# A change to a kernel

A Trainium2 kernel in raw Bass. Each change is traced through the code before it is run; then its result is given, and at the end why.

## The inputs

From the reference program:

~~~python
kernel_name = 'mk_recurrent_d1_jaxref_r4_6f8e87'
~~~

The reference program's inputs, by name, type and shape:

~~~text
L0_attn_x: float32 [4, 512, 512]
L0_attn_w_qkv: float32 [512, 1536]
L0_attn_w_out: float32 [512, 512]
L0_attn_q_gamma: float32 [32]
L0_attn_k_gamma: float32 [32]
L0_ffn_wq_gate: int32 [1408, 512]
L0_ffn_s_gate: float32 [1408]
L0_ffn_wq_up: int32 [1408, 512]
L0_ffn_s_up: float32 [1408]
L0_ffn_wq_down: int32 [512, 1408]
L0_ffn_s_down: float32 [512]
~~~

## The kernel

This version passes the check below. Parts that the changes do not touch are left out, as marked.

~~~python
from contextlib import ExitStack
import numpy as np
import concourse.bass as bass
from concourse import mybir
ALU = mybir.AluOpType
ACT = mybir.ActivationFunctionType
AX = mybir.AxisListType
F32 = mybir.dt.float32
F32R = mybir.dt.float32r
BF16 = mybir.dt.bfloat16
I32 = mybir.dt.int32
B, N, H = 4, 512, 512
NH = 16
HD = H // NH
P = 128
TB = N // P
KT = H // P
G = 4
HG = NH // G
GC = HG * HD
HID = 1408
MT = HID // P
# ... lines 23 to 39 left out
NW = 2 * P
# ... lines 41 to 45 left out
def wait(eng, sem, value):
    if isinstance(value, int) and value <= 0:
        return
    eng.wait_ge(sem, value)
def wait_slot(eng, sem, n, pos, ring=2):
    value = n - pos if pos < ring - 1 else n - ring + 1
    if isinstance(value, int) and value <= 0:
        return
    eng.wait_ge(sem, value)
def build(nc, x, w_qkv, w_out, q_gamma, k_gamma, w_gu, s_gate, s_up, w_down, s_down,
          cos_tab, sin_tab, ident, mask_w, s_dram, rd_dram, wg_dram, hf_dram, out):
    top = ExitStack()
    with top:
# ... lines 59 to 64 left out
        psum = [top.enter_context(nc.psum_tensor(f"bank{n}", [P, 512], F32)) for n in range(8)]
        QKV_PS, GU_PS, X_PS, W_PS, ST_PS, PV_PS = psum[0], psum[1], psum[2:4], psum[4], psum[5:7], psum[7]
        DN_PS, LATE_PS = psum[0:4], psum[4:8]
        pa = ExitStack()
        sb = tiles(pa)
        wq = sb("wq", [P, G, 2, KT, 3 * GC], F32R)
        wo_h = sb("wo_h", [P, KT, H], F32R)
        wo_l = sb("wo_l", [P, KT, H], F32R)
        spare = sb("spare", [P, MT * NW - TB * H])
        xr = sb("xr", [P, TB, H])
        xnt_h = sb("xnt_h", [P, KT, N], F32R)
        xnt_l = sb("xnt_l", [P, KT, N], F32R)
        with ExitStack() as early:
            stage = tiles(early)("stage", [P, KT * (G * 3 * GC + H)])
        on_h = sb("on_h", [P, G, N], F32R)
        on_l = sb("on_l", [P, G, N], F32R)
# ... lines 81 to 85 left out
        s_sb = sb("s_sb", [P, 2, H])
# ... lines 87 to 120 left out
        sdb = sb("sdb", [P, H])
# ... lines 122 to 125 left out
        wd = sb("wd", [P, MT, H], F32R)
        held_a = sb("held_a", [P, 2 * WG - MT * H])
        ht_l0 = sb("ht_l0", [P, MT, NW], F32R)
        held_k = sb("held_k", [P, WG - MT * NW])
        ht_l1 = sb("ht_l1", [P, MT, NW], F32R)
        held_b = sb("held_b", [P, AT_XR - 3 * WG - MT * NW])
        ht_h0 = sb("ht_h0", [P, MT, NW], F32R)
        ht_h1 = sb("ht_h1", [P, MT, NW], F32R)
        held_c = sb("held_c", [P, AT_CG - AT_XR - 2 * MT * NW])
        ht_l2 = sb("ht_l2", [P, MT, NW], F32R)
        ht_l3 = sb("ht_l3", [P, MT, NW], F32R)
        held_d = sb("held_d", [P, AT_KST - AT_CG - 2 * MT * NW])
        ht_h2 = sb("ht_h2", [P, MT, NW], F32R)
        ht_h3 = sb("ht_h3", [P, MT, NW], F32R)
        held_e = sb("held_e", [P, AT_MX - AT_KST - MT * N])
        xs = sb("xs", [P, TB, 2, H])
        held_f = sb("held_f", [P, AT_GU - AT_MX - 2 * TB * H])
        yt = sb("yt", [P, 2, H])
        gt = sb("gt", [P, 2, H])
        res = sb("res", [P, 2, H])
# ... lines 146 to 148 left out
        wd_raw = sb("wd_raw", [P, MT, H], I32)
        held_g = sb("held_g", [P, 2 * WG - MT * H])
        hf_raw0 = sb("hf_raw0", [P, MT, NW])
        held_l = sb("held_l", [P, WG - MT * NW])
        hf_raw1 = sb("hf_raw1", [P, MT, NW])
        held_h = sb("held_h", [P, AT_CG - 3 * WG - MT * NW])
        hf_raw2 = sb("hf_raw2", [P, MT, NW])
        hf_raw3 = sb("hf_raw3", [P, MT, NW])
        tr.close()
        ht_h, ht_l = (ht_h0, ht_h1, ht_h2, ht_h3), (ht_l0, ht_l1, ht_l2, ht_l3)
        hf_raw = (hf_raw0, hf_raw1, hf_raw2, hf_raw3)
        id_in, c_in = sem("id_in"), sem("c_in")
        w_in = [sem(f"w_in{g}") for g in range(G + 1)]
# ... lines 162 to 175 left out
        wo_full, s_ev = sem("wo_full"), sem("s_ev")
# ... lines 177 to 184 left out
        dn_full, y_ok, g_ok, sgx_ok, res_ok = (sem(n) for n in ("dn_full", "y_ok", "g_ok", "sgx_ok", "res_ok"))
        xs_in = [sem(f"xs_in{t}") for t in range(TB)]
        r_out = [sem("r_out0"), sem("r_out1")]
# ... lines 188 to 191 left out
        LAST = B * G - 1
# ... lines 193 to 198 left out
                   61: ((1, 8, MT), (2, 0, 4)), 62: ((2, 4, 8),), 63: ((2, 8, MT),)}
        LATE_SPLIT = {0: (8,), 1: (9,), 2: (10,), 3: (11,)}
        for b in range(2, B):
            LATE_SPLIT.update({4 * (b - 1) + t: tuple(2 * NC * b + v for v in part)
                               for t, part in ((1, (0, 1, 2)), (2, (3, 4)), (3, (5,)))})
        def halves(c):
            for b in range(B):
                rel = c - 16 * b - FIRST[b]
                if 0 <= rel < len(PER_BEAT[b]):
                    first = HALVES * b + sum(PER_BEAT[b][:rel])
                    return list(range(first, first + PER_BEAT[b][rel]))
            return []
        def half_at(c, index):
            found = halves(c)[index:index + 1]
            return found[0] if found else None
        def there(index, count):
            return not isinstance(index, int) or 0 <= index < count
        SM_A, SM_B, SM_C = [(0,), (0,), (0,), (0, 1)], [(), (1,), (1,), (3,)], [(), (), (2, 3), (4,)]
        SM_T = [(), (), (), (2,)]
        NB = B * G * TB
        def at(c, first):
            d, t = divmod(c - first, 16)
            return (d, t) if t < TB else (0, None)
        def xt_at(c):
            if c < 0:
                return [(0, c + 7)] if 0 <= c + 7 < TB else []
            b, k = c // 16 + 1, c % 16 - 9
# ... lines 226 to 231 stand in the diff
            b, t = r + 1 + c // 16, c % 16 - 4
            t = t if 0 <= t < TB else None
            return (b, t) if there(b, B) else (b, None)
        def sm_count(r, c):
            return SM_UNIT * 4 * r + SM_UNIT * (c // 4) + SM_BASE[c % 4]
        def int_at(q):
            a = q % 2
            return pf[:, a * N:(a + 1) * N] if q < 6 else stage[:, (2 + a) * N:(3 + a) * N]
        def load_x(eng, b, t):
            eng.dma_start(xr[:, t, :], x[b, t * P:(t + 1) * P, :]
                          if isinstance(b, int) else
                          x[bass.ds(b, 1), t * P:(t + 1) * P, :].rearrange("o p d -> (o p) d")
                          ).then_inc(x_in[t], 16)
        @block.sync
        def _(sp):
            def load_w(g):
                cols = slice(g * KT * 3 * GC, (g + 1) * KT * 3 * GC)
                sp.dma_start(stage[:, cols], w_qkv[:, cols]).then_inc(w_in[g], 16)
            load_x(sp, 0, 0)
            load_w(0)
            sp.dma_start(idf[:], ident).then_inc(id_in, 16)
            load_x(sp, 0, 1)
            for dst, src in ((ctab, cos_tab), (stab, sin_tab), (gam[:, 0, :], q_gamma.to_broadcast([P, HD])),
                             (gam[:, 1, :], k_gamma.to_broadcast([P, HD])), (msk_w[:], mask_w)):
                sp.dma_start(dst, src).then_inc(c_in, 16)
            load_x(sp, 0, 2)
            load_w(1)
            load_x(sp, 0, 3)
            for g in range(2, G):
                load_w(g)
            sp.dma_start(stage[:, G * KT * 3 * GC:], w_out).then_inc(w_in[G], 16)
            sp.dma_start(sgu[:, 0, :], s_gate).then_inc(sc_in, 16)
            sp.dma_start(sgu[:, 1, :], s_up).then_inc(sc_in, 16)
            sp.dma_start(sdb[:], s_down.to_broadcast([P, H])).then_inc(sd_in, 16)
            def int_load(q):
                wait(sp, wgc_ok, q - 1)
                if q == 6:
                    sp.wait_ge(w_lo, G + 1)
# ... lines 270 to 295 left out
            def load_hf(v):
                b, a, (m0, m1) = v // (2 * NC), v // NC % 2, CHUNKS[v % NC]
                raw = hf_raw[2 * (b % 2) + a][:, m0:m1, :]
                src = hf_dram[b, m0:m1, :, a * NW:(a + 1) * NW].rearrange("m p n -> p m n")
# ... lines 300 to 311 left out
            def den_in(i):
                sp.wait_ge(rd_ok, i + 1)
                sp.dma_start(rd_dram[0:1, :].rearrange("o (p n) -> (o p) n", n=HG * TB),
                             rd16[:]).then_inc(rd_out, 16)
# ... lines 316 to 328 left out
            def s_store(b, t):
                sp.wait_ge(s_ev, 4 * b + t + 1)
                dst = s_dram[b, t * P:(t + 1) * P, :] if isinstance(b, int) else \
                    s_dram[bass.ds(b, 1), t * P:(t + 1) * P, :].rearrange("o p d -> (o p) d")
                sp.dma_start(dst, s_sb[:, t % 2, :]).then_inc(s_out[t % 2], 16)
            def beat(r, c):
                k = c % 4
                if c % 16 == 12 and there(r + c // 16 + 2, B):
# ... lines 337 to 343 left out
                if k == 3 and there(16 * r + c + 4, NB):
                    m0_out(r, c + 4, (c + 4) // 4 % 2)
                if k == 3 and there(16 * r + c - 1, NB):
                    gather(4 * r + (c - 1) // 4, (c - 1) % 4)
                if k == 0 and c >= 0 and there(16 * r + c + 3, NB):
# ... lines 349 to 351 left out
                if t is not None and there(r + d, B):
                    s_store(r + d, t)
                if k != 3 and there(16 * r + c - 1, NB):
                    i, h = 4 * r + (c - 1) // 4, (c - 1) % 4
                    gather(i, h)
                    if h == HG - 1:
                        den_out(i)
                if k == 1 and there((c - 5) // 4, B * G):
                    den_in((c - 5) // 4)
                next_load(half_at(c, 0))
                hidden_store(half_at(c, 0))
                if k == 1 and there((c - 5) // 4, B * G):
                    den_back((c - 5) // 4)
                if c in LOAD_WD:
                    m = LOAD_WD[c]
                    sp.wait_ge(qkv_full, 52 if m < 6 else 56)
                    load_wd(m)
                for v in LOAD_HF.get(c, ()):
                    if v < 2 * NC:
                        sp.wait_ge(qkv_full, 60 if v < NC else NB)
                    else:
                        sp.wait_ge(tk_full, NB)
                        sp.wait_ge(st_full, NOP * 60)
                    for a in range(2):
                        sp.wait_ge(hf_out[a], 16 * ((MT * (v // (2 * NC) + 1) + 1 - a) // 2))
                    load_hf(v)
            run_beats(sp, beat)
            def load_xs(b, t):
                rows = slice(t * P, (t + 1) * P)
                for a, src in ((0, x), (1, s_dram)):
# ... lines 382 to 401 stand in the diff
                    sp.wait_ge(dn_full, 4 * b)
                    for v in range(2 * NC):
                        load_hf(2 * NC * (b + 1) + v)
                if TB + 1 < n <= 2 * TB + 1:
                    s_store(B - 1, n - TB - 2)
                if n:
                    store(*divmod(n - 1, TB))
                    if n - 1 + TB < B * TB:
                        nb, nt = divmod(n - 1 + TB, TB)
                        if nb == B - 1:
# ... lines 412 to 419 stand in the diff
            pool.wait_ge(ones_ok, 1)
            pool.memset(half[:], -0.5).then_inc(ones_ok, 1)
            pool.memset(sq[:, :, :, HD:HD + 1], HD * RMS_EPS).then_inc(ones_ok, 1)
            pool.memset(va[:, :, :, :, 2 * HD:VW].bitcast(F32), 1.0).then_inc(ones_ok, 1)
            pool.wait_ge(ones_ok, 4)
            def tables():
                pool.wait_ge(c_in, 16 * 5)
                for a in range(2):
                    for t in range(TB):
                        pool.tensor_tensor(cg[:, t, a, :], ctab[:, t, :], gam[:, a, :], ALU.mult).then_inc(tab_ok, 1)
                        for lo, hi in ((0, HD // 2), (HD // 2, 0)):
                            pool.tensor_tensor(sg[:, t, a, lo:lo + HD // 2], stab[:, t, lo:lo + HD // 2],
                                               gam[:, a, hi:hi + HD // 2], ALU.mult).then_inc(tab_ok, 1)
                pool.wait_ge(tab_ok, 2 * TB * 3)
            def gate_scales():
                pool.wait_ge(sc_in, 32)
                pool.tensor_scalar(hsc[:, 0, :], sgu[:, 0, :], 0.5, None, ALU.mult).then_inc(sc_ok, 1)
                pool.wait_ge(sc_ok, 1)
                pool.tensor_tensor(hsc[:, 1, :], hsc[:, 0, :], sgu[:, 1, :], ALU.mult).then_inc(sc_ok, 1)
            def rstd_block(b, t):
                n = 4 * b + t
                pool.wait_ge(ln_v, n + 1)
                pool.tensor_tensor(rstd[:, t % 2, 0:1], ve[:, t % 2, 0:1], half[:, 0:1], ALU.pow).then_inc(ln_r, 1)
            def inv_rms(n, s):
                pool.wait_ge(ss_ok, n + 1)
                pool.tensor_tensor(rr[:, s, :], ss[:, s, :], half[:], ALU.pow).then_inc(rr_ok, 1)
            def rope(n, s, t):
# ... lines 447 to 449 left out
                pool.tensor_tensor(ra[:, 0], qn[:, s], cg[:, t].rearrange("p a (o d) -> p a o d", o=1).to_broadcast(
                    [P, 2, HG, HD]), ALU.mult)
                for lo, hi in ((0, hh), (hh, 0)):
                    op = pool.tensor_tensor(
                        rb[:, 0, :, :, lo:lo + hh], qn[:, s, :, :, hi:hi + hh],
                        sg[:, t, :, lo:lo + hh].rearrange("p a (o d) -> p a o d", o=1).to_broadcast(
                            [P, 2, HG, hh]), ALU.mult)
# ... lines 457 to 461 left out
                    op = pool.affine_select(pp[:, :, a:a + P], pp[:, :, a:a + P], [[0, 2], [1, P]], ALU.is_ge, 0.0,
                                            base=0, channel_multiplier=-1)
                op.then_inc(tri_ok, 1)
            def out_sum(i):
                wait(pool, og_in, 16 * 2 * HG * (i + 1))
                wait(pool, onl_ok, i)
                pool.tensor_tensor(on[:], oh[:], ol[:], ALU.add).then_inc(os_ok, 1)
            def norm(i):
                pool.wait_ge(os_ok, i + 1)
                wait(pool, rb_in, 16 * (i + 1))
                pool.tensor_tensor(on[:], on[:], rdb[:], ALU.mult).then_inc(on_ok, 1)
            def beat(r, c):
                j, k = 16 * r + c, c % 4
                if there(j + 6, NB):
                    inv_rms(j + 6, (c + 6) % 2)
                if there(j, NB):
                    keep_past(j, 0)
                if there(j + 6, NB):
                    rope(j + 6, (c + 6) % 2, (c + 6) % 4)
                if there(j, NB):
                    keep_past(j, 1)
                b, t = ln_at(r, c)
                if t is not None:
                    rstd_block(b, t)
                if c == -7:
                    tables()
                if c == -4:
# ... lines 489 to 498 stand in the diff
        @block.scalar
        def _(act):
            def split_w(g):
                act.wait_ge(w_in[g], 16)
                if g < G:
                    act.activation(wq[:, g, 0].rearrange("p k n -> p (k n)"),
                                   stage[:, g * KT * 3 * GC:(g + 1) * KT * 3 * GC], ACT.Copy).then_inc(w_hi, 1)
                else:
                    act.activation(wo_h[:].rearrange("p k n -> p (k n)"), stage[:, G * KT * 3 * GC:],
                                   ACT.Copy).then_inc(w_hi, 1)
            def xt_high(b, t):
                n = 4 * b + t
                act.wait_ge(xt_full, n + 1)
                if t == 0:
                    wait(act, gu_full, HALVES * b)
                wait(act, qkv_full, 4 * (4 * b - 1) + t + 1)
                act.activation(xnt_h[:, :, t * P:(t + 1) * P], xt_bank(b, t)[:].rearrange("p (k n) -> p k n", k=KT),
                               ACT.Copy).then_inc(xt_hi, 1)
            def square(n, s, v, t):
                act.wait_ge(qkv_full, n + 1)
                wait(act, ss_ok, n - 1)
                act.activation(sq[:, s, :, 0:HD], QKV_PS[:, 0:2 * GC].rearrange("p (h d) -> p h d", d=HD),
                               ACT.Square).then_inc(sq_ok, 1)
                act.activation(va[:, v, t, :, 0:HD],
                               QKV_PS[:, 2 * GC:3 * GC].rearrange("p (h d) -> p h d", d=HD),
                               ACT.Copy).then_inc(vh_ok, 1)
            def t_high(n, s):
# ... lines 526 to 540 left out
            def exps(j, c, e):
                w, tile = ST_W[e], slice(ST_AT[e], ST_AT[e] + ST_W[e])
# ... lines 543 to 560 left out
                act.wait_ge(mt_full, i + 1)
                wait(act, m_in, 16 * i)
                act.activation(mrow[:], W_PS[0:(HG - 1) * TB, 0:P], ACT.Copy, scale=-1.0).then_inc(mt_ok, 1)
            def s_evac(b, t, bank=W_PS):
                n = 4 * b + t
                act.wait_ge(wo_full, n + 1)
                wait(act, s_out[t % 2], 16 * (2 * b + t // 2 + 1))
                act.activation(s_sb[:, t % 2, :], bank[:], ACT.Copy).then_inc(s_ev, 1)
            def gate(qq):
                if qq is None or qq % 2:
                    return
                n = qq // 2
                wait(act, sc_ok, 1)
                act.wait_ge(gu_full, qq + 1)
                wait(act, hf_out[n % 2], 16 * (n // 2))
                act.activation(g2[:, n % 2, :], GU_PS[:], ACT.Tanh,
                               scale=hsc[:, 0, n % MT:n % MT + 1]).then_inc(th_gate, 1)
            def high(v):
                b, a, (m0, m1) = v // (2 * NC), v // NC % 2, CHUNKS[v % NC]
                if v == NC:
                    act.wait_ge(gu_full, HALVES * B)
                    act.wait_ge(qkv_full, NB)
                if v == 2 * NC:
                    act.wait_ge(st_full, NOP * NB)
                if v == 3 * NC:
                    act.wait_ge(pv_ok, NOP * NB)
                if b > 1 and v % (2 * NC) == 0:
                    act.wait_ge(dn_full, 4 * (b - 1))
# ... lines 589 to 599 stand in the diff
                if c == 0 and isinstance(r, int) and r == 0:
                    act.wait_ge(w_lo, G + 1)
                d_s, t_s = at(c, 20)
                s_on = t_s is not None and there(r + d_s, B)
                def q_out():
                    if turned:
                        q_evac(j + 5, (c + 5) // 4 % 2, (c + 5) % 4)
                def o_out():
                    if there(j - 1, NB):
                        o_evac(j - 1, 4 * r + (c - 1) // 4, (c - 1) % 4)
                def xn_out(index):
                    for b, t in xt_at(c)[index:index + 1]:
                        xt_high(b, t)
                if turned:
                    t_high(j + 5, (c + 5) % 2)
                xn_out(0)
                gate(half_at(c - 1, 1))
                if attend:
                    exps(j, c, 0)
                xn_out(1)
                if k == 0 and c >= 0 and there(j + 3, NB):
                    m_evac(4 * r + c // 4, c // 4 % 2)
                if attend:
                    exps(j, c, 1)
                if k == 0 and (c - 8) // 4 % 4 != G - 1 and there(4 * r + (c - 8) // 4, B * G):
                    o_high(4 * r + (c - 8) // 4, (c - 8) // 4 % 4)
                if isinstance(r, int) and r == 0 and -6 <= c <= -3:
                    split_w(c + 7)
                o_out()
                gate(half_at(c, 0))
                if not s_on:
                    q_out()
                if attend:
                    exps(j, c, 2)
                if s_on:
                    s_evac(r + d_s, t_s)
                    q_out()
                if turned:
                    k_evac(j + 5, (c + 5) // 4 % 2, (c + 5) % 4)
                if there(j + 7, NB):
                    square(j + 7, (c + 7) % 2, (c + 7) // 4 % VR, (c + 7) % 4)
                if k == 3 and (c - 7) // 4 % 4 == G - 1 and there(4 * r + (c - 7) // 4, B * G):
                    o_high(4 * r + (c - 7) // 4, G - 1)
                for v in SPLIT_HF.get(c, ()):
                    high(v)
            act.sem_inc(s_out[0], 16)
            act.sem_inc(s_out[1], 16)
            split_w(0)
            run_beats(act, beat)
            for n in range(B * TB):
                b, t = divmod(n, TB)
# ... lines 651 to 660 stand in the diff
                dve.wait_ge(w_hi, g + 1)
                if g < G:
                    dve.tensor_tensor(wq[:, g, 1].rearrange("p k n -> p (k n)"),
                                      stage[:, g * KT * 3 * GC:(g + 1) * KT * 3 * GC],
                                      wq[:, g, 0].rearrange("p k n -> p (k n)").bitcast(F32),
                                      ALU.subtract).then_inc(w_lo, 1)
                else:
                    dve.tensor_tensor(wo_l[:].rearrange("p k n -> p (k n)"), stage[:, G * KT * 3 * GC:],
                                      wo_h[:].rearrange("p k n -> p (k n)").bitcast(F32),
                                      ALU.subtract).then_inc(w_lo, 1)
            def ln_stats(b, t):
                n = 4 * b + t
                s = t % 2
                wait(dve, x_in[t], 16 * (b + 1))
                dve.bn_stats(st6[:, s, 0:6], xr[:, t, :]).then_inc(ln_s, 1)
                dve.wait_ge(ln_s, n + 1)
                dve.tensor_copy(st6[:, s, 6:7], st6[:, s, 0:1])
                dve.bn_aggr(mv[:, s, 0:2], st6[:, s, 0:6]).then_inc(ln_a, 1)
                dve.wait_ge(ln_a, n + 1)
                dve.tensor_scalar(ve[:, s, 0:1], mv[:, s, 1:2], LN_EPS, None, ALU.add).then_inc(ln_v, 1)
            def ln_apply(b, t):
                n = 4 * b + t
                s = t % 2
                dve.wait_ge(ln_r, n + 1)
                dve.tensor_scalar(xr[:, t, :], xr[:, t, :], mv[:, s, 0:1], rstd[:, s, 0:1],
                                  ALU.subtract, ALU.mult).then_inc(xn_ok, 1)
            def xt_low(b, t):
                n = 4 * b + t
                dve.wait_ge(xt_hi, n + 1)
                cols = slice(t * P, (t + 1) * P)
                dve.tensor_tensor(xnt_l[:, :, cols], xt_bank(b, t)[:].rearrange("p (k n) -> p k n", k=KT),
                                  xnt_h[:, :, cols].bitcast(F32), ALU.subtract).then_inc(xt_lo, 1)
            def squares(n, s):
                dve.wait_ge(sq_ok, n + 1)
                wait(dve, rr_ok, n - 1)
                dve.tensor_reduce(ss[:, s, :], sq[:, s], AX.X, ALU.add).then_inc(ss_ok, 1)
# ... lines 697 to 701 left out
            def unit_rms(n, s):
                dve.wait_ge(rr_ok, n + 1)
                wait(dve, rope_ok, n - 1)
                dve.tensor_tensor(qn[:, s].rearrange("p a h d -> p (a h) d"),
                                  QKV_PS[:, 0:2 * GC].rearrange("p (h d) -> p h d", d=HD),
                                  rr[:, s, :].rearrange("p (h o) -> p h o", o=1).to_broadcast([P, 2 * HG, HD]),
                                  ALU.mult).then_inc(qn_ok, 1)
            def rope_sum(n, s):
# ... lines 710 to 712 left out
                dve.tensor_tensor(qp[:, s, :], ra[:, 0].rearrange("p a h d -> p (a h d)"),
                                  rb[:, 0].rearrange("p a h d -> p (a h d)"), ALU.add).then_inc(qp_ok, 1)
# ... lines 715 to 718 left out
            def p_low(j, e):
                tile = slice(ST_AT[e], ST_AT[e] + ST_W[e])
# ... lines 721 to 723 left out
            def maxima(r, c, ops):
                qb, w = c % 4, (c % 4 + 1) * P
                for o in ops:
# ... lines 727 to 733 left out
                    if heads == TURN:
                        wait(dve, m0_in, 16 * (4 * r + c // 4))
                        dve.tensor_scalar(mrow0[:], bank[0:TB, 0:P], -1.0, None, ALU.mult).then_inc(sm_ok, 1)
# ... lines 737 to 739 left out
                    for a, h in enumerate(heads):
                        col = h * TB + qb
                        op = dve.tensor_tensor_reduce(
                            bank[:, a * w:(a + 1) * w], bank[:, a * w:(a + 1) * w], msk_w[:, N - w:N], 1.0, -3.0e38,
                            ALU.add, ALU.max, mx[:, col:col + 1])
# ... lines 745 to 753 left out
            def gated(qq):
# ... lines 755 to 759 left out
                if qq % 2 == 0:
                    dve.scalar_tensor_tensor(g2[:, n % 2, :], g2[:, n % 2, :], 1.0, GU_PS[:],
                                             ALU.add, ALU.mult).then_inc(ga_ok, 1)
                else:
                    wait(dve, sc_ok, 2)
                    dve.wait_ge(ga_ok, n + 1)
                    dve.scalar_tensor_tensor(g2[:, n % 2, :], GU_PS[:], hsc[:, 1, m:m + 1], g2[:, n % 2, :],
                                             ALU.mult, ALU.mult).then_inc(hf_ok, 1)
            def gu_weights(qq):
# ... lines 769 to 774 left out
                dve.tensor_scalar(wgu[:, s].rearrange("p k n -> p (k n)"), int_at(qq).bitcast(I32),
                                  -ZERO, None, ALU.add).then_inc(wgc_ok, 1)
            def wd_weights(m):
                dve.wait_ge(wd_in[m], 16)
                dve.tensor_scalar(wd[:, m, :], wd_raw[:, m, :], -ZERO, None, ALU.add).then_inc(wd_ok, 1)
            def low(v):
                s, (m0, m1) = 2 * (v // (2 * NC) % 2) + v // NC % 2, CHUNKS[v % NC]
                dve.wait_ge(hh_ok, v + 1)
                dve.tensor_tensor(ht_l[s][:, m0:m1, :], hf_raw[s][:, m0:m1, :],
                                  ht_h[s][:, m0:m1, :].bitcast(F32), ALU.subtract).then_inc(hl_ok, 1)
            def beat(r, c):
                j, k = 16 * r + c, c % 4
                attend, mxs, rms = there(j, NB), there(j + 4, NB), there(j + 6, NB)
                if rms:
                    squares(j + 6, (c + 6) % 2)
                if there(j + 5, NB):
# ... lines 791 to 814 left out
                if isinstance(r, int) and r == 0 and c == -8:
                    dve.wait_ge(id_in, 16)
                    dve.tensor_copy(idr[:], idf[:]).then_inc(idr_ok, 1)
                if k == 0 and (c - 8) // 4 % 4 == G - 1 and there(4 * r + (c - 8) // 4, B * G):
                    o_low(4 * r + (c - 8) // 4, (c - 8) // 4 % 4)
                if attend:
                    p_low(j, 1)
                if k == 0 and (c - 8) // 4 % 4 != G - 1 and there(4 * r + (c - 8) // 4, B * G):
                    o_low(4 * r + (c - 8) // 4, (c - 8) // 4 % 4)
                if k == 1 and there(4 * r + (c - 5) // 4, B * G):
                    recip(4 * r + (c - 5) // 4)
                gated(half_at(c, 0))
                if mxs:
                    maxima(r, c + 4, SM_C[k])
                b, t = ln_at(r, c)
                if t is not None:
                    ln_stats(b, t)
                if rms:
                    rope_sum(j + 6, (c + 6) % 2)
                if attend:
                    p_low(j, 2)
                if t is not None:
                    ln_apply(b, t)
                if isinstance(r, int) and r == 0 and c in SPLIT_AT:
                    split_w(SPLIT_AT.index(c))
                gu_weights(half_at(c + 1, 0))
                gu_weights(half_at(c + 1, 1))
                if c - 1 in LOAD_WD:
                    wd_weights(LOAD_WD[c - 1])
# ... lines 844 to 863 stand in the diff
                b, t = divmod(n, TB)
                for v in LATE_SPLIT.get(n, ()):
                    low(v)
                scaled(b, t)
                if n:
# ... lines 869 to 875 stand in the diff
            def xn_turn(n_, b, t):
                n = 4 * b + t
                pe.wait_ge(xn_ok, n + 1)
                if b and t % 2:
                    wait(pe, hf_ok, MT * b)
                    wait(pe, xt_lo, n - 1)
                else:
                    wait(pe, xt_lo, n - 1 if b else n)
                    wait(pe, tk_ev, n_ + 1)
                for k in range(KT):
                    op = pe.transpose(xt_bank(b, t)[:, k * P:(k + 1) * P], xr[:, t, k * P:(k + 1) * P], idf[:])
                op.then_inc(xt_full, 1)
            def project(r, c, half_):
                n, g, t, s = 16 * r + c, c // 4 % 4, c % 4, c % 2
                if half_ == 0:
                    if g == 0:
                        b = r + c // 16
                        pe.wait_ge(xt_hi, 4 * b + t + 1)
                        pe.wait_ge(xt_lo, 4 * b + t + 1)
                    if isinstance(n, int) and n < 16:
                        pe.wait_ge(w_lo, g + 1)
                    wait(pe, sq_ok, n)
                    wait(pe, vh_ok, n)
                    wait(pe, vl_ok, n)
                    wait(pe, qn_ok, n)
                todo = [(x_, a, k) for x_, a in ((xnt_h, 0), (xnt_l, 0), (xnt_h, 1)) for k in range(KT)]
                m = len(todo) // 2
                for a, (x_, w_, k) in list(enumerate(todo))[half_ * m:half_ * m + m]:
# ... lines 904 to 925 left out
            def p_v(r, c, e):
# ... lines 927 to 932 left out
                for j, c0, w in ST_OPS[e]:
                    a = ST_AT[e] + c0
                    for part in (ph, pl):
                        op = pe.matmul(PV_PS[0:VW, j * P:N], va[:, v, j, h, :], part[:, a:a + w],
                                       start=(j == 0 and part is ph), stop=(j == 2 and part is pl))
# ... lines 938 to 956 left out
            def max_turn(r, c):
                wait(pe, sm_ok, sm_count(r, c + 1))
                wait(pe, tk_ev, min(16 * r + c + 2, NB) if isinstance(r, int) else 16 * r + c + 2)
                pe.transpose(W_PS[0:(HG - 1) * TB, 0:P], mx[:, TB:], idf[:]).then_inc(mt_full, 1)
            def out_proj(b, t, part, bank=W_PS):
                if t == 0 and part != 1:
                    wait(pe, onl_ok if part else onh_ok, 4 * b + 4)
                todo = [(o_, w_, g) for o_, w_ in ((on_h, wo_h), (on_h, wo_l), (on_l, wo_h)) for g in range(G)]
                m = len(todo) // 3
                for a, (o_, w_, g) in list(enumerate(todo))[part * m:part * m + m]:
                    op = pe.matmul(bank[:], o_[:, g, t * P:(t + 1) * P], w_[:, g, :],
                                   start=(a == 0), stop=(a == len(todo) - 1))
                if part == 2:
                    op.then_inc(wo_full, 1)
            def gate_half(qq):
                if qq is None:
                    return
                b, q = divmod(qq, HALVES)
                s, n = qq % RING, qq // 2
                if q == 0:
                    wait(pe, xt_hi, 4 * b + 4)
                    wait(pe, xt_lo, 4 * b + 4)
                if b == 0:
                    pe.wait_ge(wgc_ok, q + 1)
                else:
                    wait(pe, wg_in[s], 16 * len([v for v in range(HALVES, qq + 1) if v % RING == s]))
                if q % 2:
                    pe.wait_ge(ga_ok, n + 1)
                else:
                    wait(pe, hf_ok, n)
                todo = [(x_, k) for x_ in (xnt_h, xnt_l) for k in range(KT)]
                for a, (x_, k) in enumerate(todo):
# ... lines 989 to 996 stand in the diff
                    pe.wait_ge(vh_ok, NB)
                    pe.wait_ge(vl_ok, NB)
                    pe.wait_ge(qn_ok, NB)
                if n == 1:
                    pe.wait_ge(hf_ok, MT * B)
                if n == 2:
                    pe.wait_ge(sm_ok, SM_UNIT * B * G)
                for m in range(m0, m1):
                    if n == 0:
                        pe.wait_ge(wd_ok, m + 1)
# ... lines 1007 to 1014 stand in the diff
                j, k = 16 * r + c, c % 4
                if isinstance(r, int) and r == 0 and c == -6:
                    pe.wait_ge(idr_ok, 1)
                if isinstance(r, int) and r == 0 and c == -4:
                    pe.wait_ge(c_in, 16 * 5)
                    pe.wait_ge(ones_ok, 4)
                attend, mxs, proj = there(j, NB), there(j + 4, NB), there(j + 7, NB)
                turned, before = there(j + 5, NB), there(j - 1, NB)
                d_o, t_o = at(c, 20)
                xts = xt_at(c)
                early = isinstance(r, int) and r == 0 and c < 0
                def turn_q():
                    if turned:
                        w_free()
                        if t_o is not None and there(r + d_o, B):
                            pe.wait_ge(s_ev, 4 * (r + d_o) + t_o + 1)
                        for b, t in xts[:1]:
                            pe.wait_ge(xt_lo, 4 * b + t + 1)
                        turn(r, c + 5, 0)
                def turn_k():
                    if turned:
                        turn(r, c + 5, 1)
                def w_bank(part):
                    if t_o is not None and there(r + d_o, B):
                        if part == 0:
                            w_free()
                            wait(pe, tk_ev, min(j + 5, NB) if isinstance(j, int) else j + 5)
                        out_proj(r + d_o, t_o, part)
                    if part == 0 and early:
                        for b, t in xts:
                            xn_turn(j + 4, b, t)
                def w_free():
                    if k == 0 and attend:
                        pe.wait_ge(mt_ok, 4 * r + c // 4 + 1)
                def banks(group):
                    if mxs:
                        maxima(r, c + 4, group[k])
                if attend:
                    scores_t(r, c, 0)
                if not early and xts:
                    w_free()
                    for b, t in xts:
                        xn_turn(j + 4, b, t)
                if attend:
                    scores_t(r, c, 1)
                if k == 0 and c >= 0 and there(j + 3, NB):
                    max_turn(r, c + 3)
# ... lines 1062 to 1068 stand in the diff
                if t_o is not None or xts:
                    banks(SM_B)
                w_bank(1)
                if t_o is not None:
                    if attend:
                        scores_t(r, c, 2)
                    w_bank(2)
                    if proj:
                        project(r, c + 7, 0)
                turn_q()
                if t_o is None and not xts:
                    banks(SM_B)
                if t_o is None:
                    if attend:
                        scores_t(r, c, 2)
                    if proj:
                        project(r, c + 7, 0)
                banks(SM_C)
                if t_o is None:
                    turn_k()
                if proj:
                    project(r, c + 7, 1)
                if t_o is not None:
                    turn_k()
                gate_half(half_at(c, 1))
                for t, m0, m1 in DOWN_AT.get(c, ()):
                    down(0, t, m0, m1)
                if attend:
                    p_v(r, c, 0)
# ... lines 1098 to 1104 stand in the diff
                        wait(pe, tk_ev, NB)
                        wait(pe, mt_ok, B * G)
                    if late == 1:
                        pe.wait_ge(p_ok, NOP * NB)
                    if late == 3:
# ... lines 1110 to 1115 stand in the diff
    import concourse.bacc as bacc
    from concourse.bass_utils import run_bass_kernel_spmd
    def ar(a):
        return np.asarray(a)
    inv = (1.0 / np.float32(THETA) ** (np.arange(0, HD, 2, dtype=np.float32) / np.float32(HD))).astype(np.float32)
    ang = np.arange(N, dtype=np.float32)[:, None] * inv[None, :]
    ang = np.concatenate([ang, ang], -1)
    sign = np.where(np.arange(HD) < HD // 2, -1.0, 1.0)
    root = np.sqrt(float(HD))
    cos_tab = (np.cos(ang.astype(np.float64)) * root).astype(np.float32)
    sin_tab = (np.sin(ang.astype(np.float64)) * sign * root).astype(np.float32)
    tri = np.arange(P)
    arrays = {
        "x": np.ascontiguousarray(ar(L0_attn_x)),
        "w_qkv": np.ascontiguousarray(ar(L0_attn_w_qkv).reshape(KT, P, 3, G, GC).transpose(1, 3, 0, 2, 4)
                                      .reshape(P, G * KT * 3 * GC)),
        "w_out": np.ascontiguousarray(ar(L0_attn_w_out).reshape(KT, P, H).transpose(1, 0, 2)
                                      .reshape(P, KT * H)),
        "q_gamma": ar(L0_attn_q_gamma).reshape(1, HD),
        "k_gamma": ar(L0_attn_k_gamma).reshape(1, HD),
        "w_gu": np.ascontiguousarray(np.stack([ar(w).reshape(MT, P, KT, P).transpose(0, 3, 2, 1)
                                               for w in (L0_ffn_wq_gate, L0_ffn_wq_up)], 1).reshape(HALVES, P, KT * P)),
        "s_gate": np.ascontiguousarray(ar(L0_ffn_s_gate).reshape(MT, P).T),
        "s_up": np.ascontiguousarray(ar(L0_ffn_s_up).reshape(MT, P).T),
        "w_down": np.ascontiguousarray(ar(L0_ffn_wq_down).T.reshape(MT, P, H)),
        "s_down": ar(L0_ffn_s_down).reshape(1, H),
        "cos_tab": np.ascontiguousarray(cos_tab.reshape(TB, P, HD).transpose(1, 0, 2)),
        "sin_tab": np.ascontiguousarray(sin_tab.reshape(TB, P, HD).transpose(1, 0, 2)),
# ... lines 1144 to 1150 left out
    s_dram = nc.dram_tensor("s_dram", (B, N, H), F32, kind="Internal").ap()
# ... lines 1152 to 1154 left out
    out = nc.dram_tensor("out", (B, N, H), F32, kind="ExternalOutput").ap()
# ... lines 1156 to 1160 left out
~~~

## The check

Each version is built for the chip and then run in the instruction-level simulator with its race detector on. The run must end, and the outputs must be finite and agree with the reference within bounds. A version can fail by a data race, a semaphore race, a deadlock, NaN or inf, wrong values, a read of memory that it has not written, or a refusal by the build. The simulator fills memory that was never written with NaN and refuses most reads of bytes that still belong to an earlier tile.

## Change 1, to the kernel above

~~~diff
--- before.py
+++ after.py
@@ -226,6 +226,8 @@
             return [(b, 2 * k), (b, 2 * k + 1)] if k in (0, 1) and b < B else []
         def xt_bank(b, t):
             return GU_PS if b and t % 2 else W_PS
+        def columns(b, t, part=0):
+            return slice(part * NW, part * NW + NW) if 4 * b + t == B * TB - 1 else slice(0, H)
         def ln_at(r, c):
             if isinstance(r, int) and r == 0 and c < TB - 8:
                 return 0, c + 8
@@ -382,20 +384,18 @@
                     v = src[b, rows, :] if isinstance(b, int) else \
                         src[bass.ds(b, 1), rows, :].rearrange("o p d -> (o p) d")
                     sp.dma_start(xs[:, t, a, :], v).then_inc(xs_in[t], 16)
-            def store(b, t):
-                sp.wait_ge(res_ok, 4 * b + t + 1)
-                v = out[b, t * P:(t + 1) * P, :] if isinstance(b, int) else \
-                    out[bass.ds(b, 1), t * P:(t + 1) * P, :].rearrange("o p d -> (o p) d")
-                sp.dma_start(v, res[:, t % 2, :]).then_inc(r_out[t % 2], 16)
+            def store(b, t, part=0):
+                cols = columns(b, t, part)
+                sp.wait_ge(res_ok, 4 * b + t + part + 1)
+                sp.dma_start(out[b, t * P:(t + 1) * P, cols], res[:, t % 2, cols]).then_inc(r_out[t % 2], 16)
             sp.wait_ge(pv_ok, NOP * NB)
             for a in range(2):
                 sp.wait_ge(s_out[a], 16 * (2 * (B - 1) + 1))
+            den_in(LAST)
             load_xs(0, 0)
-            load_xs(0, 1)
-            den_in(LAST)
             den_back(LAST)
-            load_xs(0, 2)
-            load_xs(0, 3)
+            for t in range(1, TB):
+                load_xs(0, t)
             for n in range(B * TB):
                 b, t = divmod(n, TB)
                 if t == 0 and 0 < b < B - 1:
@@ -412,8 +412,9 @@
                             wait(sp, s_out[nt % 2], 16 * (2 * (B - 1) + nt // 2 + 2))
                         load_xs(nb, nt)
             store(B - 1, TB - 1)
+            store(B - 1, TB - 1, 1)
             for n in range(2):
-                sp.wait_ge(r_out[n], 16 * 2 * B)
+                sp.wait_ge(r_out[n], 16 * (2 * B + n))
         @block.gpsimd
         def _(pool):
             pool.memset(kst[KS:KS + 1, :, :, :].bitcast(F32), 1.0).then_inc(ones_ok, 1)
@@ -489,10 +490,12 @@
                     gate_scales()
                 if k == 1 and there(4 * r + (c - 5) // 4, B * G):
                     out_sum(4 * r + (c - 5) // 4)
-                if k == 3 and there(4 * r + (c - 7) // 4, B * G):
+                if k == 3 and there(4 * r + (c - 7) // 4, B * G) and c != NB - 1:
                     norm(4 * r + (c - 7) // 4)
                 if there(j, NB):
                     keep_past(j, 2)
+                if c == NB - 1:
+                    norm(LAST - 1)
             run_beats(pool, beat)
             out_sum(LAST)
             norm(LAST)
@@ -589,11 +592,11 @@
                 s = 2 * (b % 2) + a
                 act.wait_ge(hf_in[v % (2 * NC)], 16 * (b + 1))
                 act.activation(ht_h[s][:, m0:m1, :], hf_raw[s][:, m0:m1, :], ACT.Copy).then_inc(hh_ok, 1)
-            def outer(b, t):
-                n = 4 * b + t
+            def outer(b, t, part=0):
+                n, cols = 4 * b + t + part, columns(b, t, part)
                 act.wait_ge(y_ok, n + 1)
-                wait(act, sgx_ok, n - 1)
-                act.activation(gt[:, t % 2, :], yt[:, t % 2, :], ACT.Silu).then_inc(g_ok, 1)
+                wait(act, sgx_ok, n - 1 - part)
+                act.activation(gt[:, t % 2, cols], yt[:, t % 2, cols], ACT.Silu).then_inc(g_ok, 1)
             def beat(r, c):
                 j, k = 16 * r + c, c % 4
                 attend, turned = there(j, NB), there(j + 5, NB)
@@ -651,10 +654,11 @@
                 for v in LATE_SPLIT.get(n, ()):
                     high(v)
                 outer(b, t)
-                if n == 3:
+                if n == 2:
                     o_high(LAST, G - 1)
                 if TB < n <= 2 * TB:
                     s_evac(B - 1, n - TB - 1, LATE_PS[n - TB - 1])
+            outer(B - 1, TB - 1, 1)
         @block.vector
         def _(dve):
             def split_w(g):
@@ -844,20 +848,20 @@
                 for v in SPLIT_HF.get(c, ()):
                     low(v)
             run_beats(dve, beat)
-            def scaled(b, t):
-                n = 4 * b + t
+            def scaled(b, t, part=0):
+                n, cols = 4 * b + t + part, columns(b, t, part)
                 dve.wait_ge(dn_full, n + 1)
-                wait(dve, g_ok, n - 1)
-                dve.tensor_tensor(yt[:, t % 2, :], DN_PS[t][:], sdb[:], ALU.mult).then_inc(y_ok, 1)
-            def finish(b, t):
-                n = 4 * b + t
+                wait(dve, g_ok, n - 1 - part)
+                dve.tensor_tensor(yt[:, t % 2, cols], DN_PS[t][:, cols], sdb[:, cols], ALU.mult).then_inc(y_ok, 1)
+            def finish(b, t, part=0):
+                n, cols = 4 * b + t + part, columns(b, t, part)
                 s = t % 2
                 dve.wait_ge(g_ok, n + 1)
                 wait(dve, xs_in[t], 32 * (b + 1))
                 wait(dve, r_out[s], 16 * (2 * b + t // 2))
-                dve.tensor_tensor(res[:, s, :], gt[:, s, :], xs[:, t, 1, :], ALU.mult).then_inc(sgx_ok, 1)
+                dve.tensor_tensor(res[:, s, cols], gt[:, s, cols], xs[:, t, 1, cols], ALU.mult).then_inc(sgx_ok, 1)
                 dve.wait_ge(sgx_ok, n + 1)
-                dve.tensor_tensor(res[:, s, :], res[:, s, :], xs[:, t, 0, :], ALU.add).then_inc(res_ok, 1)
+                dve.tensor_tensor(res[:, s, cols], res[:, s, cols], xs[:, t, 0, cols], ALU.add).then_inc(res_ok, 1)
             dve.wait_ge(sd_in, 16)
             recip(LAST)
             for n in range(B * TB):
@@ -869,7 +873,9 @@
                     finish(*divmod(n - 1, TB))
                 if n == 3:
                     o_low(LAST, G - 1)
+            scaled(B - 1, TB - 1, 1)
             finish(B - 1, TB - 1)
+            finish(B - 1, TB - 1, 1)
         @block.tensor
         def _(pe):
             pe.wait_ge(id_in, 16)
@@ -989,8 +995,8 @@
                     op = pe.matmul(GU_PS[:], wgu[:, s, k, :], x_[:, k, :],
                                    start=(a == 0), stop=(a == len(todo) - 1))
                 op.then_inc(gu_full, 1)
-            def down(b, t, m0=0, m1=MT):
-                n = 4 * b + t
+            def down(b, t, m0=0, m1=MT, part=0):
+                n, out_ = 4 * b + t, columns(b, t, part)
                 wait(pe, y_ok, n - 3)
                 if n == 0 and m0 == 0:
                     pe.wait_ge(sq_ok, NB)
@@ -1007,8 +1013,8 @@
                     if t % 2 == 0 and m % 4 == 0:
                         pe.wait_ge(hl_ok, 2 * NC * b + NC * (t // 2) + m // 4 + 1)
                     s, cols = 2 * (b % 2) + t // 2, slice(t % 2 * P, t % 2 * P + P)
-                    pe.matmul(DN_PS[t][:], ht_h[s][:, m, cols], wd[:, m, :], start=(m == 0), stop=False)
-                    op = pe.matmul(DN_PS[t][:], ht_l[s][:, m, cols], wd[:, m, :], start=False, stop=(m == MT - 1))
+                    pe.matmul(DN_PS[t][:, out_], ht_h[s][:, m, cols], wd[:, m, out_], start=(m == 0), stop=False)
+                    op = pe.matmul(DN_PS[t][:, out_], ht_l[s][:, m, cols], wd[:, m, out_], start=False, stop=(m == MT - 1))
                 if m1 == MT:
                     op.then_inc(dn_full, 1)
             def beat(r, c):
@@ -1062,7 +1068,11 @@
                 banks(SM_A)
                 w_bank(0)
                 if before:
+                    if c == NB:
+                        down(0, 3, 0, 4)
                     p_v(r, c - 1, 1)
+                    if c == NB:
+                        down(0, 3, 4, 8)
                     p_v(r, c - 1, 2)
                 gate_half(half_at(c, 0))
                 banks(SM_T)
@@ -1098,7 +1108,7 @@
             run_beats(pe, beat)
             for n in range(len({t for parts in DOWN_AT.values() for t, _, _ in parts}), B * TB):
                 b, t = divmod(n, TB)
-                down(b, t)
+                down(b, t, 8 if n == 3 else 0)
                 if TB < n <= 2 * TB:
                     late = n - TB - 1
                     if late == 0:
@@ -1110,6 +1120,7 @@
                         pe.wait_ge(o_ev, NB)
                     for part in range(3):
                         out_proj(B - 1, late, part, LATE_PS[late])
+            down(B - 1, TB - 1, part=1)
 def kernel(L0_attn_x, L0_attn_w_qkv, L0_attn_w_out, L0_attn_q_gamma, L0_attn_k_gamma,
            L0_ffn_wq_gate, L0_ffn_s_gate, L0_ffn_wq_up, L0_ffn_s_up, L0_ffn_wq_down, L0_ffn_s_down):
     import ml_dtypes
~~~

### Trace

1. The hunks in order.
- `columns` is new: only tile 15 (b=3, t=3) is cut, into columns 0:256 and 256:512 (`NW = 2 * P`).
- SP: `store` takes `part`, touching `res_ok`, `r_out`, `res`, `out`. `den_in(LAST)` moves ahead of the `load_xs` calls. There is one extra store, and the final `r_out` wait changes.
- Pool: `norm(14)` moves behind `keep_past(j, 2)` at c=63.
- ACT: `outer` takes `part` (`y_ok`, `sgx_ok`, `g_ok`, `gt`, `yt`). `o_high(LAST)` moves from n=3 to n=2. There is one extra `outer`.
- DVE: `scaled` and `finish` take `part` (`dn_full`, `g_ok`, `sgx_ok`, `res_ok`, bank `DN_PS[3]`), with extra calls after the loop.
- PE: `down` takes `part`. `down(0, 3, 0, 4)` and `down(0, 3, 4, 8)` enter beat c=64, the tail resumes tile 3 at m=8, and `down(3, 3, part=1)` comes last.

2. `store` counts. `wait_ge(res_ok, 4 * b + t + part + 1)` gives 1 for tile 0, 8 for tile 7, 16 for tile 15 part 0 and 17 for part 1. `finish` increments `res_ok` once per call: 15 whole tiles plus two halves make 17. On `r_out[1]` there are eight odd tiles plus the extra half, so 9·16 = 144. The end asks for `16 * (2 * B + n)`, which is 128 for n=0 and 144 for n=1. The counts agree. `b` is a Python integer in that loop, so dropping `bass.ds` costs nothing.

3. Can the two half stores sharing `r_out[1]` confuse a wait? `finish` for either half waits for 16·(6+1) = 112. The part 0 store waits for `res_ok` 16, which follows part 0's own wait for 112, so all seven earlier stores had landed by then. Part 1's wait is already met on the same engine. The only later wait is the full total of 144. Closed.

4. `den_in(LAST)` first: could SP stall in a cycle? It waits for `rd_ok`, raised by `recip(LAST)`, which DVE issues before its tail loop and which needs no `xs` load. `den_back(LAST)` comes before the loads of tiles 1 to 3, so `norm(LAST)` does not depend on those loads either. `finish(0, 0)` needs only `load_xs(0, 0)`, and that follows `den_in`. No cycle is visible. The bodies of `den_back` and `recip` are left out.

5. `norm` at c=63: k=3 and (63-7)//4 = 14 = `LAST - 1`, so it is the same call issued later. Its consumer `o_high(14)` is in beat 64, since (64-8)//4 = 14. `keep_past(63, 2)` follows beat 63's exponentials, which precede that `o_high`. Its own waits are left out, but nothing printed makes them depend on norm 14.

6. `o_high(LAST)` after `outer(0, 2)`: ACT now blocks there until `norm(LAST)` is done. That needs SP's gathers, `den_in` and `den_back`, all ahead of anything waiting for ACT's `g_ok` 4. DVE's `o_low(LAST)` stays at n=3, after the high part. Batch 2's output projection, the last earlier reader of the slice of `on_h` that `o_high(LAST)` overwrites, is in beats 52 to 55. Nothing printed conflicts.

7. Tile 3 on PE in beat 64. `DOWN_AT` names t = 0, 1, 2, so its set has length 3 and the tail begins at n=3; `down(b, t, 8 if n == 3 else 0)` resumes at m=8. `start=(m == 0)` occurs only in the first piece and `stop` at m=10, so chunks 0–3, 4–7 and 8–10 form one group. The bank is `DN_PS[3]` = psum[3], which is `X_PS[1]`. Is it free? Tile 2 at beat 61 already waited for `SM_UNIT * B * G`, covering every maximum. Are its operands ready? t=3 is odd and skips `hl_ok`, but it uses the same `ht_h[1]` and `ht_l[1]` as tile 2, whose m=0, 4, 8 waits ended at beat 63. At c=64 `mxs` is false, `xt_at` is empty and `at(64, 20)` yields t=None, so nothing else enters bank 3. `p_v` uses bank 7. Closed.

8. `outer` for tile 15: part 0 has n=15, waits `y_ok` 16 and `sgx_ok` 14; part 1 has n=16, waits `y_ok` 17 and `sgx_ok` 14. `gt[:, 1]` was last read by finish 13, which makes `sgx_ok` 14. The halves use disjoint columns. For `scaled`, `dn_full` is 16 then 17 and `g_ok` 14 both times, covering `yt[:, 1]`. DVE's order is scaled 15a, finish 14, scaled 15b, finish 15a, finish 15b. ACT's is outer 15a, `s_evac` where due, outer 15b. Each wait has its producer ahead of it, so no deadlock appears.

9. Now the PSUM side of the split. PE ends with `down(3, 3)` and then, with only the condition `TB < n <= 2 * TB` false for n=15 between them, `down(B - 1, TB - 1, part=1)`. Its waits: `wait(pe, y_ok, n - 3)` with n=15 (`part` is not added) is `y_ok` 12, met when tile 11 left bank 3. The `hl_ok` line is skipped for odd t. So PE starts part 1 as soon as part 0 is issued. Both write `DN_PS[t][:, out_]`, that is psum[3], columns 0:256 and then 256:512.

10. What else touches psum[3] then? Part 0's last matmul raises `dn_full` to 16, releasing `dve.wait_ge(dn_full, n + 1)` for n=15. `dve.tensor_tensor(yt[:, t % 2, cols], DN_PS[t][:, cols], ...)` then reads psum[3] columns 0:256 on 128 partitions. Meanwhile PE streams 22 matmuls into columns 256:512 of the same bank on the same partitions. Does any wait separate them? The one that could is `y_ok` 16, raised by that DVE read, and PE asks only for 12. Nothing orders the pair.

11. Do the disjoint columns save it? The Trainium skill's PSUM page says a TensorE write and a VectorE access in one bank and quadrant at the same time is a collision whether or not the bytes are the same, with no arbitration. The first matmul of part 1 has `start=True`, which also clears the written bits of the whole 2 KiB bank, including the half being read. Elsewhere the printed code guards by bank: odd `gate_half` calls wait `ga_ok`, `w_free` waits `mt_ok`, and `down` waits `y_ok` n-3.

12. Could timing hide it? The read is released by part 0's end, just when part 1's run of matmuls begins, so overlap is the expected schedule. A byte-only detector that gives the start flag no extent would miss it, since columns 0:256 and 256:512 do not overlap and the values would be right.

13. Legality: the moving operand `wd[:, m, out_]` has 256 columns, and the output is 1 KiB within one bank. `sdb[:, cols]` and `xs[:, t, 1, cols]` are slices of tiles already loaded. No new SBUF tile appears.

14. Weighing: the counts, the moved `norm`, `o_high` and `den_in`, and the early tile 3 all close. The one fault is PE writing the second half of psum[3] while DVE reads the first half, with no wait on `y_ok` 16. The forecast is a PSUM bank conflict at the last tile; the remaining doubt is whether the detector judges by bank or only by bytes.

Verdict before the run: it fails with a data race (chance of passing: 29 in 100).

### Result

The version failed with a data race.

~~~text
PsumBankConflict: PSUM bank conflict (core 0): DVE READ(bank3) and the earlier PE WRITE(bank3) both use PSUM bank 3, partitions 0-31, and nothing orders them: the earlier instruction is PE instruction #3668 and engine DVE is only synchronized with PE instructions through #3648.
Prior Instruction I-12446 :  PE Matmult out=[dt.float32@bank3_set+256:[[512, 128], [1, 256]]] in=[dt.float32r@wd_set+4864:[[5632, 128], [1, 256]], dt.float32r@ht_l3_set+2432:[[2816, 128], [1, 128]]] start_tensor_calc=False stop_tensor_calc=False tile_size=(128, 128) tile_position=(0, 0) 
Current Instruction I-6990 : DVE TensorTensor wait:S[g_ok]>=14 out=[dt.float32@yt_set+512:[[1024, 128], [1, 256]]] in=[dt.float32@bank3_set:[[512, 128], [1, 256]], dt.float32@sdb_set:[[512, 128], [1, 256]]] op=AluOpType.mult  update:S[y_ok]++1
~~~

## Trying a fix

Steps 9 and 10 found this. The Prior PE Matmult writes `bank3_set+256` with `wd_set+4864` (m=9, columns 256:512) for part 1; the Current DVE read of `bank3_set` columns 0:256 is part 0's `scaled`, synchronized only through PE #3648, short of #3668.

~~~diff
--- before.py
+++ after.py
@@ -853,5 +853,5 @@
                 dve.wait_ge(dn_full, n + 1)
                 wait(dve, g_ok, n - 1 - part)
-                dve.tensor_tensor(yt[:, t % 2, cols], DN_PS[t][:, cols], sdb[:, cols], ALU.mult).then_inc(y_ok, 1)
+                dve.tensor_tensor(yt[:, t % 2, cols], DN_PS[n % 4][:, cols], sdb[:, cols], ALU.mult).then_inc(y_ok, 1)
             def finish(b, t, part=0):
                 n, cols = 4 * b + t + part, columns(b, t, part)
@@ -997,5 +997,5 @@
                 op.then_inc(gu_full, 1)
             def down(b, t, m0=0, m1=MT, part=0):
-                n, out_ = 4 * b + t, columns(b, t, part)
+                n, out_ = 4 * b + t + part, columns(b, t, part)
                 wait(pe, y_ok, n - 3)
                 if n == 0 and m0 == 0:
@@ -1014,6 +1014,6 @@
                         pe.wait_ge(hl_ok, 2 * NC * b + NC * (t // 2) + m // 4 + 1)
                     s, cols = 2 * (b % 2) + t // 2, slice(t % 2 * P, t % 2 * P + P)
-                    pe.matmul(DN_PS[t][:, out_], ht_h[s][:, m, cols], wd[:, m, out_], start=(m == 0), stop=False)
-                    op = pe.matmul(DN_PS[t][:, out_], ht_l[s][:, m, cols], wd[:, m, out_], start=False, stop=(m == MT - 1))
+                    pe.matmul(DN_PS[n % 4][:, out_], ht_h[s][:, m, cols], wd[:, m, out_], start=(m == 0), stop=False)
+                    op = pe.matmul(DN_PS[n % 4][:, out_], ht_l[s][:, m, cols], wd[:, m, out_], start=False, stop=(m == MT - 1))
                 if m1 == MT:
                     op.then_inc(dn_full, 1)
~~~

Part 1 becomes n=16 and uses bank 0, so PE waits for `y_ok` 13, raised when tile 12 left that bank. DVE reads it after `dn_full` 17. Part 0 keeps bank 3, which PE no longer touches. Late projections use banks 4 to 7, and every other tile has n % 4 equal to t. Semaphore totals and space are unchanged. The remaining risk is a fault in the last half's stores that this stop hid. Chance of passing: 90 in 100.

The patched version passed the check.

The pass confirms that part 1 in psum[0], guarded by `y_ok` 13, leaves no conflict that the check sees; the patched version was not run on a chip. The patch cures the fault and keeps the split and the overlap. It gives up only an earlier start of part 1, before tile 12's read. Keeping psum[3] and waiting for `y_ok` 16 would also mend it, but would give up that overlap.

## Why change 1 failed

The deciding rule, in the Trainium skill's PSUM page and in the message, goes by bank and quadrant, not by bytes. By that page a chip is harmed too: overlap raises `PSUM_COLLISION`, and colliding reads mostly return wrong data.

Before the change, tile 15 was one group with no later PE write, and `wait(pe, y_ok, n - 3)` protected each bank's reuse.

The trace in hindsight. Steps 9 to 11 decided it, and they hold. The result settles the doubt in steps 12 and 14 whether the detector looks only at bytes: it reported disjoint columns. Steps 4, 5 and 6 rest partly on left-out bodies (`recip`, `den_back`, `keep_past`, `o_high`); the pass of the patched version shows only that the checker found no fault in those moves. The trace named no second fault, and the run showed none.

To carry over. When one PSUM tile is split into column halves so that a reader can start on the first half while PE writes the second, check that the halves lie in different banks or that PE waits for the first read; disjoint columns of one bank do not separate them.
